# A change to a kernel

A Trainium2 kernel in raw Bass. Each change is traced through the code before it is run; then its result is given, and at the end why.

## The inputs

From the reference program:

~~~python
kernel_name = 'mk_seq_preln_d1_jaxref_r8_38cda3'
_drawn_inputs = setup_inputs
def setup_inputs(seed: int=0):
    np.random.seed(seed)
    _w = jnp.asarray
    def _L0_attn_setup():
        import jax, jax.numpy as jnp
        import numpy as np
        HEADS, D_MODEL, D_V = (16, 128, 64)
        D_K = D_MODEL // HEADS
        key = jax.random.key(seed)
        k1, k2, k3, k4, k5 = jax.random.split(key, 5)
        B, T = (2, 256)
        s = 1.0 / np.sqrt(D_MODEL)
        return {'x': jax.random.normal(k1, (B, T, D_MODEL), dtype=jnp.float32), 'Wq': jax.random.normal(k2, (D_MODEL, HEADS * D_K), dtype=jnp.float32) * s, 'Wk': jax.random.normal(k3, (D_MODEL, HEADS * D_K), dtype=jnp.float32) * s, 'Wv': jax.random.normal(k4, (D_MODEL, HEADS * D_V), dtype=jnp.float32) * s, 'Wo': jax.random.normal(k5, (HEADS * D_V, D_MODEL), dtype=jnp.float32) * (1.0 / np.sqrt(HEADS * D_V))}
    _L0_attn_in = _L0_attn_setup()
    def _L0_ffn_setup():
        import jax, jax.numpy as jnp
        import numpy as np
        NUM_EXPERTS = 8
        EXPERT_CAPACITY = 2.0
        key = jax.random.key(seed)
        k1, k2, k3, k4 = jax.random.split(key, 4)
        B, T, C, H, E = (4, 512, 128, 512, NUM_EXPERTS)
        x = jax.random.normal(k1, (B, T, C), jnp.float32)
        gate_w = jax.random.normal(k2, (C, E), jnp.float32) * 0.02
        w1 = jax.random.normal(k3, (E, C, H), jnp.float32) * 0.02
        w2 = jax.random.normal(k4, (E, H, C), jnp.float32) * 0.02
        return {'x': x, 'gate_w': gate_w, 'w1': w1, 'w2': w2}
    _L0_ffn_in = _L0_ffn_setup()
    _d = {'L0_attn_x': _L0_attn_in['x'], 'L0_attn_Wq': _L0_attn_in['Wq'], 'L0_attn_Wk': _L0_attn_in['Wk'], 'L0_attn_Wv': _L0_attn_in['Wv'], 'L0_attn_Wo': _L0_attn_in['Wo'], 'L0_ffn_gate_w': _L0_ffn_in['gate_w'], 'L0_ffn_w1': _L0_ffn_in['w1'], 'L0_ffn_w2': _L0_ffn_in['w2']}
    _x0 = _d['L0_attn_x']
    _d['L0_attn_x'] = jax.random.normal(jax.random.fold_in(jax.random.key(seed), 1), (16, 256, 128), dtype=_x0.dtype)
    del _x0
    return _d
def setup_inputs(seed=0):
    import zlib
    import numpy as np
    out = dict(_drawn_inputs(seed))
    spreads = {}
    factors = {'L0_ffn_gate_w': 5.358, 'L0_ffn_w1': 4.79, 'L0_ffn_w2': 4.711}
    for name, (base, spread) in spreads.items():
        noise = np.random.default_rng([zlib.crc32(name.encode()), seed]).standard_normal(out[name].shape)
        drawn = base * np.exp(spread * noise) if base else spread * noise
        out[name] = jnp.asarray(drawn.astype(out[name].dtype))
    for name, factor in factors.items():
        out[name] = (out[name] * factor).astype(out[name].dtype)
    return out
~~~

## The kernel

This version passes the check below. Parts that the changes do not touch are left out, as marked.

~~~python
import numpy as np
import concourse.bass as bass
from concourse import mybir
from contextlib import ExitStack
F32 = mybir.dt.float32
F32R = mybir.dt.float32r
BF16 = mybir.dt.bfloat16
U32 = mybir.dt.uint32
ALU = mybir.AluOpType
ACT = mybir.ActivationFunctionType
AX = mybir.AxisListType
P = 128
B, T, D = 16, 256, 128
TB = T // P
H, DK, DV = 16, 8, 64
HG = 4
G = H // HG
ROWS = P // HG
HALF = P // 2
UNITS = B * G
E, FF = 8, 512
CAP = 2 * T // E
HC = FF // P
EPS = 1e-5
MASKED = -1e30
RING = 2
EP = E // 2
QB = 4
LB = 2
LOADS = B // LB
LAST = B - QB
PASS = B // 2
STATIC = 10
# ... lines 34 to 39 stand in the diff
TOPS_BEHIND = {3: range(0, 6), 4: range(10, 15)}
LAST_PLACES_AT = 12
GATHERED_AT = {1: (5,), 2: (6,), 3: (7,), 8: (12,), 9: (13,), 10: (14,), 11: (15,)}
def has(index, n):
    return not isinstance(index, int) or 0 <= index < n
def await_count(engine, sem, count):
    if not isinstance(count, int) or count > 0:
        engine.wait_ge(sem, count)
# ... lines 48 to 52 left out
def f32(ap):
    return ap.bitcast(F32)
def block_kernel(nc, x, w_q, w_k, w_v, w_o, gate_w, w1, w2, out):
    x_tiles = x.rearrange("b (t p) d -> p (b t) d", p=P)
    out_tiles = out.rearrange("b (t p) d -> p (b t) d", p=P)
    with ExitStack() as ctx:
        def sb(name, shape, dt=F32, scope=ctx):
            return scope.enter_context(nc.sbuf_tensor(name, shape, dt))
        def ps(name, shape):
            return ctx.enter_context(nc.psum_tensor(name, shape, F32))
# ... lines 63 to 69 stand in the diff
        gate_sb = sb("gate_sb", [P, E])
        neg_half = sb("neg_half", [P, TB])
# ... lines 72 to 86 left out
        shifted = sb("shifted", [P, PASS * TB, E])
        total = sb("total", [P, PASS * TB])
        inv_total = sb("inv_total", [P, PASS * TB])
        probs = sb("probs", [P, TB, PASS, E])
# ... lines 91 to 93 left out
        top8 = sb("top8", [HALF, CAP // 8, 8])
        top_at = sb("top_at", [HALF, CAP // 8, 8], U32)
        tok_row = sb("tok_row", [HALF, CAP], BF16)
        tok_twice = sb("tok_twice", [HALF, 2, CAP])
        prob_twice = sb("prob_twice", [HALF, 2, CAP])
        slot_tok = sb("slot_tok", [P, EP, B])
# ... lines 100 to 106 stand in the diff
        with ExitStack() as early:
            def sa(name, shape, dt=F32):
                return sb(name, shape, dt, early)
            k_diag_even = sa("k_diag_even", [P, G, HG, T], F32R)
            k_diag = [k_diag_even, sa("k_diag_odd", [P, G, HG, T], F32R)]
            qT = [sa(f"qT{r}", [P, G, T], F32R) for r in range(RING)]
# ... lines 113 to 130 left out
            wo_sb = sa("wo_sb", [P, H * DV // P, D])
# ... lines 132 to 137 left out
            xn1 = sa("xn1", [P, TB, D])
            early_end = nc.sbuf_base
        w1_hi = sb("w1_hi", [P, E, FF], F32R)
        xin = [[sb(f"xin_hi{r}", [P, E, QB, CAP], F32R), sb(f"xin_lo{r}", [P, E, QB, CAP], F32R)] for r in range(RING)]
# ... lines 142 to 153 stand in the diff
        s0_ps = ps("s0_ps", [P, HG, P])
        s1_ps = ps("s1_ps", [P, HG, T])
        t_ps = [ps(f"t_ps{r}", [P, 512]) for r in range(RING)]
        ctx_ps = ps("ctx_ps", [P, 2, T])
        misc_ps = [ps(f"misc_ps{r}", [P, 512]) for r in range(RING)]
        pick_ps = [misc_ps[0][:, :].rearrange("p (e s) -> p e s", e=E),
                   s0_ps[:, :, :].rearrange("p i (a s) -> p (i a) s", a=2)]
        h_ps = [s1_ps[:, 2 * r:2 * r + 2, :] for r in range(RING)]
        y_ps = t_ps[1][:, :].rearrange("p (q d) -> p q d", q=QB)
        side_ps = t_ps[0]
        out_ps = ctx_ps[:, :, :].rearrange("p t (a d) -> p t a d", a=2)
        last_out_ps = [to.rearrange("p (t a d) -> p t a d", t=TB, a=2)
                       for to in (misc_ps[0][:, :], s0_ps[:, :, :].rearrange("p i q -> p (i q)"),
                                  t_ps[0][:, :], misc_ps[1][:, :])]
        last_place = [half for part in (xin_hi[0], xin_lo[0]) for half in
                      (part[:, 0:EP, :, :].rearrange("p e q s -> p e (q s)"),
                       part[:, EP:E, :, :].rearrange("p e q s -> p e (q s)"))]
# ... lines 171 to 178 stand in the diff
            return place[b % RING][:, :, :] if b < LAST else last_place[b - LAST]
        XPARTS = (0, 1, 4, 8, 12, 16)
# ... lines 181 to 208 left out
        qk_loaded = sem("qk_loaded")
# ... lines 210 to 217 left out
        filled0 = sem("filled0")
# ... lines 219 to 225 left out
        ctx_ready = sem("ctx_ready")
        wo_done = sem("wo_done")
        x1_ready = sem("x1_ready")
# ... lines 229 to 240 left out
        w2_loaded = sem("w2_loaded")
# ... lines 242 to 256 left out
        pick_done = sem("pick_done")
        xin_hi_ready = sem("xin_hi_ready")
# ... lines 259 to 264 stand in the diff
        y_lo_ready = sem("y_lo_ready")
        place_ready = sem("place_ready")
        out_done = sem("out_done")
        out_hi_added = sem("out_hi_added")
        out_ready = sem("out_ready")
        stored = sem("stored")
        QK_STORES = 16 * 8
        QK_LOADS = 16 * (1 + HG)
# ... lines 273 to 286 left out
        def at(u, units):
            return isinstance(u, int) and u in units
        block = ctx.enter_context(nc.Block())
        @block.sync
        def _(sp):
            def load_x(i):
                part = slice(XPARTS[i] * TB, XPARTS[i + 1] * TB)
                sp.dma_start(x_all[:, part, :], x_tiles[:, part, :]).then_inc(x_loaded[i], 16)
            def load_rows(b, groups, loaded, heads=range(HG)):
                sp.dma_start(f32(qT[b % RING][:, groups, :]),
                             q_rows.rearrange("(j i) r d t -> (i r d) j t", j=G)[:, groups, :]).then_inc(loaded, 16)
                for i in heads:
                    sp.dma_start(f32(k_diag[b % RING][i * ROWS:(i + 1) * ROWS, groups, i, :]),
                                 k_rows.rearrange("(j i) r d t -> i (r d) j t", j=G)[i][:, groups, :]).then_inc(loaded, 16)
            w2_parts = w2.rearrange("e (k p) c -> p e k c", p=P)
            load_x(0)
            sp.dma_start(wv_raw[:, :], w_v).then_inc(wv_loaded, 16)
            load_x(1)
            sp.dma_start(wo_sb[:, :, :], w_o.rearrange("(c p) n -> p c n", p=P)).then_inc(wo_loaded, 16)
            sp.dma_start(gate_sb[:, :], gate_w).then_inc(wo_loaded, 16)
            for b in range(B):
                sp.wait_ge(qk_hi_done, b + 1)
                await_count(sp, qk_loaded, QK_LOADS * b)
# ... lines 310 to 312 left out
                sp.wait_ge(qk_lo_done, b + 1)
# ... lines 314 to 316 left out
                sp.wait_ge(qk_stored, QK_STORES * (b + 1))
                if b < RING:
                    sp.wait_ge(zeroed[b], 3 + b)
                await_count(sp, s1_done, G * (b - 1))
# ... lines 321 to 327 left out
                if b == 4:
                    sp.dma_start(w1_raw[:, :, :], w1.rearrange("e c h -> c e h")).then_inc(w1_loaded, 16)
                if b == 6:
                    sp.dma_start(w2_first[:, :, :, :], w2_parts[:, 0:EP, :, :]).then_inc(w2_loaded, 16)
            rows = tok_rows.rearrange("(b e) s -> b (e s)", e=E)
            def store_toks(p):
                part = slice(p * HALF, (p + 1) * HALF)
                sp.wait_ge(row_ready[p], 1)
                sp.dma_start(tok_rows[part, :], tok_row[:, :]).then_inc(row_stored, 16)
                sp.wait_ge(row_stored, 16 * (p + 1))
            def load_toks(i):
                await_count(sp, pick_ready, (i - 1) * LB)
                if i < RING:
                    sp.wait_ge(qk_done, B)
                    sp.wait_ge(xT_done, B)
                    sp.wait_ge(w_lo, 3)
                sp.dma_start(toks[i % RING][:, :, :],
# ... lines 345 to 348 left out
            sp.wait_ge(ctx_done, UNITS - G)
            sp.dma_start(w2_rest[:, :, :, :], w2_parts[:, EP:E, :, :]).then_inc(w2_loaded, 16)
            for i in range(RING, LOADS // 2):
                load_toks(i)
# ... lines 353 to 361 stand in the diff
            nc.gpsimd.memset(ident[:, :], 0.0).then_inc(consts, 1)
# ... lines 363 to 367 left out
            for m in (ident, ident_bf):
# ... lines 369 to 384 left out
            def half_products():
# ... lines 386 to 394 left out
                for at in (HALF - 1, P - 1):
                    nc.gpsimd.affine_select(out=half_masks[:, 1, :], in_=half_masks[:, 1, :], compare_op=ALU.not_equal,
                                            fill=MASKED, base=-at, pattern=[[0, HALF]], channel_multiplier=1).then_inc(halves, 1)
                    nc.gpsimd.affine_select(out=half_rows[:, 1, lower], in_=half_rows[:, 1, lower], compare_op=ALU.not_equal,
                                            fill=1.0, base=-at, pattern=[[0, HALF]], channel_multiplier=1).then_inc(halves, 1)
                    nc.gpsimd.affine_select(out=half_rows[:, 1, upper], in_=half_rows[:, 1, upper], compare_op=ALU.not_equal,
                                            fill=0.0, base=-at, pattern=[[0, HALF]], channel_multiplier=1).then_inc(halves, 1)
                    pool.wait_ge(halves, 7 if at < HALF else 10)
# ... lines 403 to 412 left out
            def split_w1(e):
# ... lines 414 to 419 stand in the diff
                    if j == 1 and has(b + 2, B):
# ... lines 421 to 423 left out
                    if has(u, UNITS):
                        pool.wait_ge(inv0, u + 1)
                        await_count(pool, t_done, (u - 1) * 3)
# ... lines 427 to 430 left out
                    if has(u, UNITS):
                        pool.wait_ge(inv1, u + 1)
                        nc.gpsimd.tensor_tensor(
# ... lines 434 to 439 stand in the diff
            norm1_scale(0)
# ... lines 441 to 443 left out
            for j in range(1, G):
# ... lines 445 to 453 left out
            norm_scale(B - 2)
# ... lines 455 to 465 stand in the diff
            act.dma_start(wqk_raw[:, 1, :], w_k).then_inc(wqk_loaded, 16)
            act.wait_ge(wqk_loaded, 32)
            for w in range(2):
                nc.scalar.activation(wqk_hi[:, w, :], wqk_raw[:, w, :], ACT.Copy,
                                     scale=(DK ** -0.5 if w == 0 else 1.0)).then_inc(w_hi, 1)
            def zero_keys(r, j, done):
                act.wait_ge(consts, 4)
                nc.scalar.activation(k_diag[r][:, j, :, :].rearrange("p i t -> p (i t)"),
                                     eps_sb[:, 0:1].broadcast_to([P, HG * T]), ACT.Copy, scale=0.0).then_inc(done, 1)
            def repeat_weights():
                act.wait_ge(w_hi, 2)
                for w in range(2):
                    nc.scalar.activation(own_w_hi[:, w, :].rearrange("p (i r d) -> p i r d", i=HG, r=4),
                                         bcast(f32(wqk_hi[:, w, 0:HG * DK]).rearrange("p (i d) -> p i d", i=HG), 2, 4),
                                         ACT.Copy).then_inc(own_w, 1)
            def split_norms(b, par, source=misc_ps[0]):
                act.wait_ge(xT_done, b + 1)
                nc.scalar.activation(xT_hi[par][:, :], source[:, 0:T], ACT.Copy).then_inc(xT_hi_done, 1)
            def split_qk(b):
                act.wait_ge(qk_done, b + 1)
                await_count(act, qk_stored, QK_STORES * b)
                nc.scalar.activation(qk_hi[:, :, :], misc_ps[0][:, :].rearrange("p (a t) -> p a t", a=2),
                                     ACT.Copy).then_inc(qk_hi_done, 1)
            def copy_values(w, q, vb, source=misc_ps[0]):
                act.wait_ge(v_done, w + 1)
                await_count(act, ctx_done, w - q - G)
                nc.scalar.activation(v_sb[vb][:, q % 2, (q // 2) * 512:(q // 2 + 1) * 512],
                                     source[:, :], ACT.Copy).then_inc(v_ready, 1)
# ... lines 494 to 499 left out
            def copy_turned(w, rm):
                act.wait_ge(t_done, w * 3 + 1)
                await_count(act, ctx_done, w - 1)
                nc.scalar.activation(probT[rm][:, 0:512], t_ps[rm][:, :], ACT.Copy).then_inc(t_act, 1)
            def copy_turned_late(w, rm):
                act.wait_ge(t_done, w * 3 + 2)
                nc.scalar.activation(probT[rm][:, 512:1024], t_ps[1 - rm][:, :], ACT.Copy).then_inc(t_act, 1)
            def copy_xg(b):
                act.wait_ge(xn2_ready, b + 1)
                nc.scalar.activation(xg_hi[:, bass.ds(b * TB, TB), :], xn2[:, :, :], ACT.Copy).then_inc(xg_hi_done, 1)
            def split_w1(ep):
                pair = slice(2 * ep, 2 * ep + 2)
                if ep == 0:
                    act.wait_ge(w1_loaded, 16)
                    act.wait_ge(s1_done, UNITS - G)
                    act.wait_ge(s0_done, UNITS - G)
                nc.scalar.activation(w1_hi[:, pair, :], w1_raw[:, pair, :], ACT.Copy).then_inc(w1_hi_done, 1)
# ... lines 517 to 519 left out
            def copy_xin(b):
# ... lines 521 to 524 left out
                await_count(act, h_done, (b // QB - 1) * 16)
                nc.scalar.activation(xin_hi[b // QB % RING][:, :, b % QB, :], pick_ps[b % RING],
# ... lines 527 to 534 stand in the diff
                    act.wait_ge(ctx_done, UNITS)
                    act.wait_ge(t_done, 3 * UNITS)
                await_count(act, out_done, (m // QB - 1) * QB)
                nc.scalar.activation(y_parts[m // QB % RING][:, :, m % EP, 0, :], y_sb[m % RING][:, :, :],
                                     ACT.Copy).then_inc(y_hi_ready, 1)
            def batch(b, par):
                for j in range(G):
                    u = b * G + j
                    r1, r2, rm = (j + 1) % RING, j % RING, (j + 1) % RING
                    if has(u + 1, UNITS):
                        act.wait_ge(max0, u + 2)
                        await_count(act, normed, u * 2)
# ... lines 547 to 574 left out
            nc.scalar.activation(wv_hi[:, :], wv_raw[:, :], ACT.Copy).then_inc(w_hi, 1)
# ... lines 576 to 586 left out
            for i in range(2, HG):
                act.dma_start(f32(k_diag[0][i * ROWS:(i + 1) * ROWS, 1:G, i, :]),
                              k_rows.rearrange("(j i) r d t -> i (r d) j t", j=G)[i][:, 1:G, :]).then_inc(qk_loaded, 16)
# ... lines 590 to 593 left out
            copy_values(1, 1, 0, misc_ps[1])
            batches(act, batch)
            copy_turned(63, 1)
# ... lines 597 to 602 stand in the diff
                split_w1(ep)
            for n in range(B + 2):
# ... lines 605 to 607 left out
                if n < B:
                    if n == 0:
                        act.wait_ge(v_done, UNITS)
# ... lines 611 to 617 stand in the diff
                        gelu(n, k)
                        if k == 1:
# ... lines 620 to 625 left out
                        if n == 2 and k == 3:
                            weights(1)
                            nc.scalar.activation(holds_gelu[:, :], eps_sb[:, 0:1], ACT.Gelu)
# ... lines 629 to 633 left out
        def _(dve):
# ... lines 635 to 649 left out
            def split_qk_weights():
                dve.wait_ge(w_hi, 2)
                nc.vector.scalar_tensor_tensor(out=wqk_lo[:, 0, :], in0=wqk_raw[:, 0, :], scalar=DK ** -0.5,
                                               in1=f32(wqk_hi[:, 0, :]), op0=ALU.mult, op1=ALU.subtract).then_inc(w_lo, 1)
                nc.vector.tensor_tensor(wqk_lo[:, 1, :], wqk_raw[:, 1, :], f32(wqk_hi[:, 1, :]),
                                        ALU.subtract).then_inc(w_lo, 1)
# ... lines 656 to 688 left out
            def norm1(b):
                dve.wait_ge(rstd1_done, b + 1)
                await_count(dve, xT_done, b)
                norm(xn1, lambda tb: x_all[:, b * TB + tb, :], mv1, rstd1, xn1_ready)
            def split_norms(b, par, source=misc_ps[0]):
                dve.wait_ge(xT_hi_done, b + 1)
                nc.vector.tensor_tensor(xT_lo[par][:, :], source[:, 0:T], f32(xT_hi[par][:, :]),
                                        ALU.subtract).then_inc(xT_ready, 1)
            def split_qk(b):
                dve.wait_ge(qk_hi_done, b + 1)
                nc.vector.tensor_tensor(qk_lo[:, :, :], misc_ps[0][:, :].rearrange("p (a t) -> p a t", a=2),
                                        f32(qk_hi[:, :, :]), ALU.subtract).then_inc(qk_lo_done, 1)
            def add_x(b):
                tiles = bass.ds(b * TB, TB)
                dve.wait_ge(wo_done, (b + 1) * G)
                nc.vector.tensor_tensor(x_all[:, tiles, :], misc_ps[1][:, 0:T].rearrange("p (t d) -> p t d", t=TB),
                                        x_all[:, tiles, :], ALU.add).then_inc(x1_ready, 1)
# ... lines 706 to 759 left out
            def top_round(p, s):
                k, part = s // 3, s % 3
# ... lines 762 to 771 left out
            def tops(p):
                dve.wait_ge(found[p], CAP // 8)
# ... lines 774 to 781 left out
            def slots(p):
                dve.wait_ge(twiceT_done[p], 1)
                for to, at_ in ((slot_tok, T), (slot_prob, T + HALF)):
                    by_pair = side_ps[:, at_:at_ + HALF].rearrange("p (b ep h) -> p h ep b", b=PASS, h=2)
                    for half in range(2):
                        rows = slice(half * CAP, (half + 1) * CAP)
                        nc.vector.tensor_copy(to[rows, :, p * PASS:(p + 1) * PASS],
                                              by_pair[rows, half, :, :]).then_inc(slots_ready[p], 1)
            def picks(b):
# ... lines 791 to 795 left out
                await_count(dve, pick_done, b - 1)
# ... lines 797 to 800 left out
            def split_xin(b):
# ... lines 802 to 804 left out
                await_count(dve, h_done, (b // QB - 1) * 16)
                nc.vector.tensor_tensor(xin_lo[b // QB % RING][:, :, b % QB, :], pick_ps[b % RING],
                                        f32(xin_hi[b // QB % RING][:, :, b % QB, :]), ALU.subtract).then_inc(xin_lo_ready, 1)
# ... lines 808 to 811 left out
            def placing(b):
# ... lines 813 to 819 left out
                for ep in range(EP):
                    last = nc.vector.tensor_scalar(place_of(b)[:, ep, :], col_no[:, :],
                                                   slot_tok[:, ep, b:b + 1], None, ALU.is_equal)
                last.then_inc(place_ready, 1)
            def add_out(b):
                tiles = slice(b * TB, (b + 1) * TB)
                dve.wait_ge(out_done, b + 1)
                nc.vector.tensor_tensor(x_all[:, tiles, :], out_ps_of(b)[:, :, 0, :], x_all[:, tiles, :],
                                        ALU.add).then_inc(out_hi_added, 1)
# ... lines 829 to 834 stand in the diff
                if m == 0:
                    dve.wait_ge(normed, 2 * UNITS)
# ... lines 837 to 842 stand in the diff
                    r1, r2, rm = (j + 1) % RING, j % RING, (j + 1) % RING
# ... lines 844 to 852 left out
                    if has(u + 2, UNITS) and has(u + 1, UNITS):
                        nc.vector.tensor_copy(s0_ps[:, :, :], bcast(causal[:, :], 1, HG)).then_inc(filled0, 1)
# ... lines 855 to 926 left out
            nc.vector.tensor_tensor(wv_lo[:, :], wv_raw[:, :], f32(wv_hi[:, :]), ALU.subtract).then_inc(w_lo, 1)
# ... lines 928 to 932 left out
            nc.vector.tensor_copy(s0_ps[:, :, :], bcast(causal[:, :], 1, HG)).then_inc(filled0, 1)
# ... lines 934 to 957 left out
            for n in range(B + 2):
# ... lines 959 to 977 left out
                if LAST_PLACES_AT <= n < LAST_PLACES_AT + QB:
                    dve.wait_ge(h_done, 4 * LAST)
# ... lines 980 to 992 stand in the diff
                    take_gathered(b)
# ... lines 994 to 998 left out
                if has(b, LAST):
                    add_out(b)
                b = {4: -1, 5: 1}.get(n, n - 3)
                if has(b, LAST):
                    await_count(dve, out_done, b - 1)
                    placing(b)
            for b in range(LAST, B):
                add_out(b)
        @block.tensor
        def _(pe):
# ... lines 1009 to 1034 left out
            def first_scores(q, kb):
                nc.tensor.matmul(s0_ps[:, :, :], qT[kb][:, q, 0:P], k_diag[kb][:, q, :, 0:P], start=False, stop=True,
                                 skip_group_check=True).then_inc(s0_done, 1)
# ... lines 1038 to 1049 left out
            def turn(w, rm):
# ... lines 1051 to 1053 left out
                for f in range(2):
                    await_count(pe, *((t_act, w * 2) if f == 0 else (t_dve, w)))
# ... lines 1056 to 1067 left out
            def contexts(w, g, vb, r):
# ... lines 1069 to 1071 left out
                await_count(pe, ctx_ready, w)
# ... lines 1073 to 1106 left out
            def turn_tops(p):
                pe.wait_ge(twice_ready[p], 2)
                nc.tensor.transpose(side_ps[:, T:T + HALF], tok_twice[:, :, :].rearrange("p h s -> p (h s)"), ident[0:HALF, 0:HALF])
                nc.tensor.transpose(side_ps[:, T + HALF:T + P], prob_twice[:, :, :].rearrange("p h s -> p (h s)"),
                                    ident[0:HALF, 0:HALF]).then_inc(twiceT_done[p], 1)
            def gather(b):
# ... lines 1113 to 1115 left out
                await_count(pe, xin_lo_ready, b - 1)
# ... lines 1117 to 1121 left out
            def hidden(n, k):
                quarter = n // QB
                if k == 0:
                    if n < EP:
                        pe.wait_ge(w1_ready, 2 * n + 2)
                    pe.wait_ge(xin_hi_ready, (quarter + 1) * QB)
                    pe.wait_ge(xin_lo_ready, (quarter + 1) * QB)
                    if n == 0:
                        pe.wait_ge(exp1, UNITS)
                e = 2 * (n % EP) + k // 2
                await_count(pe, h_ready, 4 * n + k - 1)
                for c in range(2):
# ... lines 1134 to 1136 left out
                    to = h_ps[k % 2][:, c, :]
                    nc.tensor.matmul(to, w1_hi[:, e, at_], xh, start=True, stop=False)
# ... lines 1139 to 1158 stand in the diff
                    for ep in pairs:
                        last = nc.tensor.matmul(out_ps_of(b)[:, tb, :, :], place_of(b)[:, ep, tb * P:(tb + 1) * P],
                                                y_parts[b // QB % RING][:, b % QB, ep, :, :],
# ... lines 1162 to 1167 stand in the diff
                    r1, r2, rm = (j + 1) % RING, j % RING, (j + 1) % RING
                    if has(u + 1, UNITS):
                        await_count(pe, exp1, u + 1)
                        second_scores((j + 1) % G, par if j < 3 else 1 - par)
                    if has(u - 2, UNITS):
                        w, g = u - 2, (j - 2) % G
                        vb = par if j >= 2 else 1 - par
                        contexts(w, g, vb, r2)
                    if j == 2 and has(b + 2, B):
                        await_count(pe, v_ready, u + 2)
                        turn_first_norms(b + 2)
                    if j == 3 and has(b + 2, B):
                        pe.wait_ge(xT_ready, b + 3)
                        await_count(pe, v_ready, u + 2)
# ... lines 1182 to 1190 left out
                    if j == 1 and has(b - 2, B):
                        pe.wait_ge(xn2_ready, b - 1)
                        pe.wait_ge(v_ready, u + 2 if has(u + 1, UNITS) else UNITS)
                        await_count(pe, gate_ready, b - 2 if has(b - 3, B) else 0)
                        turn_norms(b - 2, misc_ps[0])
                    if has(u - 3, UNITS):
                        w, g = u - 3, (j - 3) % G
                        pe.wait_ge(ctx_ready, w + 1)
                        if g == 0:
                            await_count(pe, x1_ready, b)
# ... lines 1201 to 1205 left out
                    if at(u, (62,)):
                        gather(0)
# ... lines 1208 to 1213 stand in the diff
                        if at(u, (0,)):
                            pe.wait_ge(qk_lo_done, 2)
                        if at(u, (44,)):
                            pe.wait_ge(rounds[0], 1)
                        if j == 0:
                            await_count(pe, gate_ready, b - 2 if has(b - 3, B) else 0)
                        if j == 1:
                            await_count(pe, x2T_ready, b - 1 if has(b - 2, B) else 0)
                        if j == 2 and has(b + 2, B):
                            pe.wait_ge(xT_ready, b + 3)
# ... lines 1224 to 1234 stand in the diff
            pe.wait_ge(xT_ready, 1)
            queries_keys(0)
# ... lines 1237 to 1239 left out
            first_scores(0, 0)
            pe.wait_ge(halves, 10)
            second_scores(0, 0)
            turn_first_norms(1, misc_ps[1])
# ... lines 1244 to 1251 left out
            pe.wait_ge(qk_loaded, QK_LOADS)
            pe.wait_ge(filled0, 1)
# ... lines 1254 to 1258 left out
            pe.wait_ge(ctx_ready, 62)
# ... lines 1260 to 1265 left out
            pe.wait_ge(ctx_ready, 63)
# ... lines 1267 to 1272 left out
            pe.wait_ge(ctx_ready, 64)
            project(63, 3, 1)
            hidden(0, 3)
            pe.wait_ge(gate_ready, B - 2)
            pe.wait_ge(slots_ready[0], 4)
# ... lines 1278 to 1284 stand in the diff
                    hidden(n, 0)
                    hidden(n, 1)
# ... lines 1287 to 1289 left out
                for b in GATHERED_AMID.get(n, ()):
                    gather(b)
# ... lines 1292 to 1302 stand in the diff
                    turn_tops(1)
                if n == 3:
                    pe.wait_ge(gate_ready, B)
                    turn_probs(1, side_ps[0:HALF, 0:T])
                if n == 1:
# ... lines 1308 to 1340 stand in the diff
        arrays[f"in_{name}"] = a
        aps.append(nc.dram_tensor(f"in_{name}", a.shape, mybir.dt.from_np(a.dtype), kind="ExternalInput").ap())
    result = nc.dram_tensor("out_0", [B, T, D], F32, kind="ExternalOutput").ap()
# ... lines 1344 to 1346 left out
~~~

## The check

Each version is built for the chip and then run in the instruction-level simulator with its race detector on. The run must end, and the outputs must be finite and agree with the reference within bounds. A version can fail by a data race, a semaphore race, a deadlock, NaN or inf, wrong values, a read of memory that it has not written, or a refusal by the build. The simulator fills memory that was never written with NaN and refuses most reads of bytes that still belong to an earlier tile.

## Change 1, to the kernel above

~~~diff
--- before.py
+++ after.py
@@ -34,6 +34,7 @@
 GATHERED_AMID = {7: (8, 9)}
 GATHERED_AFTER = {7: (10, 11)}
 SPLIT_UNITS = (60, 61, 62)
+W2_UNITS = tuple(range(47, 55))
 W1_UNITS = (59, 60, 61, 62)
 TOP_UNITS = {**{u: (u - 45,) for u in range(45, 56)}, **{u: tuple(range(11 + 3 * (u - 56), 14 + 3 * (u - 56))) for u in range(56, 60)}}
 TOPS_AHEAD = {4: range(6, 10), 5: range(15, 23)}
@@ -63,7 +64,11 @@
         def sem(name):
             return ctx.enter_context(nc.semaphore(name))
         x_all = sb("x_all", [P, B * TB, D])
+        with nc.sbuf_tensor("h_raw", [P, RING, 2, QB * CAP], F32) as h_raw:
+            pass
         xg_hi = sb("xg_hi", [P, B * TB, D], F32R)
+        with nc.sbuf_tensor("y_turned", [P, RING, QB, 2 * CAP], F32) as y_turned:
+            pass
         xg_lo = sb("xg_lo", [P, B * TB, D], F32R)
         gate_logit = sb("gate_logit", [P, B * TB, E])
         ident = sb("ident", [P, P])
@@ -100,7 +105,10 @@
         slot_prob = sb("slot_prob", [P, EP, B])
         tok_no = sb("tok_no", [P, TB])
         col_no = sb("col_no", [P, T], BF16)
-        w2_first = sb("w2_first", [P, EP, HC, D])
+        with nc.sbuf_tensor("w2_first", [P, EP, HC, D], F32) as w2_first:
+            pass
+        w2_first_lo = sb("w2_first_lo", [P, EP, HC, D], F32R)
+        w2_first_hi = sb("w2_first_hi", [P, EP, HC, D], F32R)
         with nc.sbuf_tensor("w1_raw", [P, E, FF], F32) as w1_raw:
             pass
         w1_lo = sb("w1_lo", [P, E, FF], F32R)
@@ -142,12 +150,16 @@
         xin_hi, xin_lo = [pair[0] for pair in xin], [pair[1] for pair in xin]
         y_sb = [sb(f"y_sb{r}", [P, QB, D]) for r in range(RING)]
         y_parts = [sb(f"y_parts{r}", [P, QB, EP, 2, D], F32R) for r in range(RING)]
-        w2_rest = sb("w2_rest", [P, EP, HC, D])
-        hT = [sb(f"hT{r}", [P, 2, HC, QB * CAP]) for r in range(RING)]
+        with nc.sbuf_tensor("w2_rest", [P, EP, HC, D], F32) as w2_rest:
+            pass
+        w2_rest_lo = sb("w2_rest_lo", [P, EP, HC, D], F32R)
+        h_hi = sb("h_hi", [P, 4, 2, QB * CAP], F32R)
+        h_lo = sb("h_lo", [P, 4, 2, QB * CAP], F32R)
         place = [sb(f"place{r}", [P, EP, T], F32R) for r in range(RING)]
         pick = [sb(f"pick{r}", [P, TB, E * CAP], F32R) for r in range(RING)]
         toks = [sb(f"toks{r}", [P, LB, E * CAP], BF16) for r in range(RING)]
         assert nc.sbuf_base == early_end
+        w2_rest_hi = sb("w2_rest_hi", [P, EP, HC, D], F32R)
         q_rows = nc.dram_tensor("q_rows", [H, 4, DK, T], F32).ap()
         k_rows = nc.dram_tensor("k_rows", [H, 4, DK, T], F32).ap()
         tok_rows = nc.dram_tensor("tok_rows", [P, CAP], BF16).ap()
@@ -171,8 +183,13 @@
         own_w_hi, own_w_lo = [k_diag[1][:, 0, k, :].rearrange("p (w c) -> p w c", w=2) for k in range(2)]
         own_hi = k_diag[1][:, 0, 2:4, :]
         own_ps = misc_ps[1][:, :].rearrange("p (w t) -> p w t", w=2)
-        def w2_of(e):
+        yT_ps = misc_ps[1][:, :].rearrange("p (h q s) -> p h q s", h=2, q=QB)
+        def w2_hi_of(e):
+            return w2_first_hi[:, e, :, :] if e < EP else w2_rest_hi[:, e - EP, :, :]
+        def w2_raw_of(e):
             return w2_first[:, e, :, :] if e < EP else w2_rest[:, e - EP, :, :]
+        def w2_lo_of(e):
+            return w2_first_lo[:, e, :, :] if e < EP else w2_rest_lo[:, e - EP, :, :]
         def out_ps_of(b):
             return out_ps if b < LAST else last_out_ps[b - LAST]
         def place_of(b):
@@ -259,6 +276,11 @@
         xin_lo_ready = sem("xin_lo_ready")
         h_done = sem("h_done")
         h_ready = sem("h_ready")
+        h_lo_ready = sem("h_lo_ready")
+        w2_hi_done = sem("w2_hi_done")
+        w2_ready = sem("w2_ready")
+        yT_done = sem("yT_done")
+        yT_ready = sem("yT_ready")
         y_done = sem("y_done")
         y_ready = sem("y_ready")
         y_hi_ready = sem("y_hi_ready")
@@ -353,9 +375,9 @@
             store_toks(1)
             for i in range(LOADS // 2, LOADS):
                 load_toks(i)
-            with sp.Fori(0, B) as b:
+            for b in range(B):
                 sp.wait_ge(out_ready, b + 1)
-                sp.dma_start(out_tiles[:, bass.ds(b * TB, TB), :], x_all[:, bass.ds(b * TB, TB), :]).then_inc(stored, 16)
+                sp.dma_start(out_tiles[:, b * TB:(b + 1) * TB, :], x_all[:, b * TB:(b + 1) * TB, :]).then_inc(stored, 16)
             sp.wait_ge(stored, 16 * B)
         @block.gpsimd
         def _(pool):
@@ -414,6 +436,24 @@
                 pool.wait_ge(w1_hi_done, e // 2 + 1)
                 nc.gpsimd.tensor_tensor(w1_lo[:, e, :], w1_raw[:, e, :], f32(w1_hi[:, e, :]),
                                         ALU.subtract).then_inc(w1_ready, 1)
+            def split_w2(e, step):
+                if step == 0:
+                    pool.wait_ge(w2_loaded, 16)
+                    nc.gpsimd.tensor_copy(w2_first_hi[:, e, :, :], w2_first[:, e, :, :]).then_inc(w2_hi_done, 1)
+                else:
+                    pool.wait_ge(w2_hi_done, e + 1)
+                    nc.gpsimd.tensor_tensor(w2_lo_of(e), w2_raw_of(e), f32(w2_hi_of(e)),
+                                            ALU.subtract).then_inc(w2_ready, 1)
+            def split_h(n, k):
+                pool.wait_ge(h_ready, 4 * n + k + 1)
+                await_count(pool, yT_done, 2 * n - 1 + k // 2)
+                nc.gpsimd.tensor_tensor(h_lo[:, k, :, :], h_raw[:, k % RING, :, :], f32(h_hi[:, k, :, :]),
+                                        ALU.subtract).then_inc(h_lo_ready, 1)
+            def split_y(m):
+                parts = y_parts[m // QB % RING]
+                pool.wait_ge(y_hi_ready, m + 1)
+                nc.gpsimd.tensor_tensor(parts[:, :, m % EP, 1, :], y_sb[m % RING][:, :, :],
+                                        f32(parts[:, :, m % EP, 0, :]), ALU.subtract).then_inc(y_lo_ready, 1)
             def batch(b, par):
                 for j in range(G):
                     u, r = b * G + j, j % RING
@@ -434,6 +474,8 @@
                             probn[r][:, HG * P:].rearrange("p (i k) -> p i k", i=HG),
                             prob[r][:, HG * P:].rearrange("p (i k) -> p i k", i=HG),
                             bcast(inv[:, r, 1, :], 2, T), ALU.mult).then_inc(normed, 1)
+                    if at(u, W2_UNITS):
+                        split_w2(*divmod(u - W2_UNITS[0], 2))
                     if at(u, SPLIT_UNITS):
                         split_w1(u - SPLIT_UNITS[0])
             mask_shapes()
@@ -455,11 +497,14 @@
             for e in range(4, E):
                 split_w1(e)
             norm_scale(B - 1)
-            for m in range(B):
-                parts = y_parts[m // QB % RING]
-                pool.wait_ge(y_hi_ready, m + 1)
-                nc.gpsimd.tensor_tensor(parts[:, :, m % EP, 1, :], y_sb[m % RING][:, :, :],
-                                        f32(parts[:, :, m % EP, 0, :]), ALU.subtract).then_inc(y_lo_ready, 1)
+            for e in range(EP, E):
+                split_w2(e, 1)
+            for n in range(B + 1):
+                for k in range(4):
+                    if k == 2 and has(n - 2, B):
+                        split_y(n - 2)
+                    if n < B:
+                        split_h(n, k)
         @block.scalar
         def _(act):
             act.dma_start(wqk_raw[:, 0, :], w_q).then_inc(wqk_loaded, 16)
@@ -527,8 +572,15 @@
                                      ACT.Copy).then_inc(xin_hi_ready, 1)
             def gelu(n, k):
                 act.wait_ge(h_done, 4 * n + k + 1)
-                nc.scalar.activation(hT[n % RING][:, k // 2, 2 * (k % 2):2 * (k % 2) + 2, :],
-                                     h_ps[k % 2], ACT.Gelu).then_inc(h_ready, 1)
+                await_count(act, h_lo_ready, 4 * n + k - 1)
+                nc.scalar.activation(h_raw[:, k % RING, :, :], h_ps[k % 2], ACT.Gelu)
+                await_count(act, yT_done, 2 * n - 1 + k // 2)
+                nc.scalar.activation(h_hi[:, k, :, :], h_ps[k % 2], ACT.Gelu).then_inc(h_ready, 1)
+            def split_w2(e):
+                if e == EP:
+                    act.wait_ge(w2_loaded, 32)
+                    act.wait_ge(w2_hi_done, EP)
+                nc.scalar.activation(w2_hi_of(e), w2_raw_of(e), ACT.Copy).then_inc(w2_hi_done, 1)
             def split_y(m):
                 act.wait_ge(y_ready, m + 1)
                 if m == 0:
@@ -597,6 +649,8 @@
             copy_xin(2)
             copy_turned_late(63, 1)
             copy_xin(3)
+            for e in range(EP, E):
+                split_w2(e)
             nc.scalar.activation(holds_gelu[:, :], eps_sb[:, 0:1], ACT.Gelu)
             copy_xg(B - 2)
             for ep in range(len(W1_UNITS), EP):
@@ -611,7 +665,6 @@
                     if n == 1:
                         act.wait_ge(wo_done, UNITS)
                         act.wait_ge(qk_stored, QK_STORES * B)
-                    await_count(act, y_done, n - 1)
                     for k in range(4):
                         if k == 2 and has(m, B):
                             split_y(m)
@@ -829,6 +882,11 @@
                 dve.wait_ge(out_hi_added, b + 1)
                 nc.vector.tensor_tensor(x_all[:, tiles, :], out_ps_of(b)[:, :, 1, :], x_all[:, tiles, :],
                                         ALU.add).then_inc(out_ready, 1)
+            def copy_y(m):
+                dve.wait_ge(yT_done, 2 * (m + 1))
+                await_count(dve, y_done, m - 1)
+                nc.vector.tensor_copy(y_turned[:, m % RING, :, :].rearrange("p q (h s) -> p h q s", h=2),
+                                      yT_ps).then_inc(yT_ready, 1)
             def scale_y(m):
                 dve.wait_ge(slots_ready[m // QB * QB // PASS], 4)
                 dve.wait_ge(y_done, m + 1)
@@ -837,6 +895,13 @@
                 await_count(dve, y_lo_ready, m - 1)
                 chances = slot_prob[:, m % EP, m // QB * QB:(m // QB + 1) * QB]
                 nc.vector.tensor_tensor(y_sb[m % RING][:, :, :], y_ps, bcast(chances, 2, D), ALU.mult).then_inc(y_ready, 1)
+            def split_last_y():
+                m = B - 1
+                parts = y_parts[m // QB % RING]
+                dve.wait_ge(y_hi_ready, m + 1)
+                dve.wait_ge(y_lo_ready, m)
+                nc.vector.tensor_tensor(parts[:, :, m % EP, 1, :], y_sb[m % RING][:, :, :],
+                                        f32(parts[:, :, m % EP, 0, :]), ALU.subtract).then_inc(y_lo_ready, 1)
             def batch(b, par):
                 for j in range(G):
                     u = b * G + j
@@ -980,13 +1045,17 @@
                     placing(LAST + n - LAST_PLACES_AT)
                 m = n - 1
                 if has(m, B):
-                    scale_y(m)
+                    copy_y(m)
                 if n == 1:
                     copy_x2T(B - 1, side_ps)
                 if n == 3:
                     copy_probs(1, side_ps[0:HALF, 0:T])
                 for s in TOPS_BEHIND.get(n, ()):
                     top_round(1, s)
+                if has(m, B):
+                    scale_y(m)
+                if m == B - 1:
+                    split_last_y()
                 if n == 7:
                     picks(PASS + 4)
                 for b in GATHERED_AFTER.get(n, ()):
@@ -1139,20 +1208,29 @@
                     nc.tensor.matmul(to, w1_hi[:, e, at_], xl, start=False, stop=False)
                     last = nc.tensor.matmul(to, w1_lo[:, e, at_], xh, start=False, stop=True)
                 last.then_inc(h_done, 1)
-            def expert_out(m):
-                pe.wait_ge(h_ready, 4 * (m + 1))
+            def expert_out(m, half):
+                e = 2 * (m % EP) + half
+                pe.wait_ge(h_lo_ready, 4 * m + 2 * half + 2)
                 if m < EP:
-                    pe.wait_ge(w2_loaded, 16 * (m // 2 + 1))
+                    pe.wait_ge(w2_ready, e + 1)
+                if half == 0:
+                    if m == 0:
+                        pe.wait_ge(x1_ready, B)
+                    await_count(pe, yT_ready, m)
+                for c in range(HC):
+                    hi, lo = [part[:, 2 * half + c // 2, c % 2, :] for part in (h_hi, h_lo)]
+                    for w, h in ((w2_hi_of, hi), (w2_hi_of, lo), (w2_lo_of, hi)):
+                        last = nc.tensor.matmul(misc_ps[1][:, half * QB * CAP:(half + 1) * QB * CAP], w(e)[:, c, :], h,
+                                                start=(c == 0 and h is hi and w is w2_hi_of),
+                                                stop=(c == HC - 1 and w is w2_lo_of))
+                last.then_inc(yT_done, 1)
+            def turn_y(m):
+                pe.wait_ge(yT_ready, m + 1)
                 if m == 0:
                     pe.wait_ge(t_dve, UNITS)
                 await_count(pe, y_ready, m)
                 for q in range(QB):
-                    for c in range(HC):
-                        for half in range(2):
-                            last = nc.tensor.matmul(y_ps[half * CAP:(half + 1) * CAP, q, :],
-                                                    hT[m % RING][:, half, c, q * CAP:(q + 1) * CAP],
-                                                    w2_of(2 * (m % EP) + half)[:, c, :],
-                                                    start=(c == 0), stop=(c == HC - 1))
+                    last = nc.tensor.transpose(y_ps[:, q, :], y_turned[:, m % RING, q, :], ident[:, :])
                 last.then_inc(y_done, 1)
             def out_product(b, pairs):
                 for tb in range(TB):
@@ -1162,6 +1240,13 @@
                                                 start=(ep == 0 and (b < LAST or tb == 0)), stop=(ep == EP - 1),
                                                 skip_group_check=b >= LAST)
                 return last
+            def add_up(b):
+                pe.wait_ge(place_ready, b + 1)
+                pe.wait_ge(y_lo_ready, (b // QB + 1) * EP)
+                if b == 0:
+                    pe.wait_ge(ctx_ready, UNITS)
+                await_count(pe, out_ready, b)
+                out_product(b, range(EP)).then_inc(out_done, 1)
             def batch(b, par):
                 for j in range(G):
                     u = b * G + j
@@ -1208,6 +1293,11 @@
                     if at(u, (63,)):
                         gather(1)
                     if has(u + 2, UNITS):
+                        if j == 2:
+                            pe.wait_ge(qk_loaded, QK_LOADS * (b + 2))
+                        await_count(pe, filled0, u + 2)
+                        first_scores((j + 2) % G, par if j < 2 else 1 - par)
+                    if has(u + 2, UNITS):
                         w, q = u + 2, (j + 2) % G
                         xb = par if j < 2 else 1 - par
                         await_count(pe, v_ready, w)
@@ -1224,11 +1314,6 @@
                         if j == 3 and has(b + 2, B):
                             pe.wait_ge(qk_lo_done, b + 3)
                         values(q, xb)
-                    if has(u + 2, UNITS):
-                        if j == 2:
-                            pe.wait_ge(qk_loaded, QK_LOADS * (b + 2))
-                        await_count(pe, filled0, u + 2)
-                        first_scores((j + 2) % G, par if j < 2 else 1 - par)
             turn_first_norms(0)
             pe.wait_ge(w_hi, 2)
             pe.wait_ge(w_lo, 2)
@@ -1278,7 +1363,8 @@
             pe.wait_ge(xn2_ready, B - 1)
             turn_norms(B - 2, side_ps)
             gather(4)
-            for n in range(1, B + 2):
+            expert_out(0, 0)
+            for n in range(1, B + 1):
                 for b in GATHERED_AT.get(n, ()):
                     gather(b)
                 if has(n, B):
@@ -1292,11 +1378,14 @@
                 if n == 2:
                     pe.wait_ge(x2T_ready, B)
                     gate(B - 1, side_ps)
-                if has(n - 1, B):
-                    expert_out(n - 1)
+                b = n - 5
+                if n == B:
+                    add_up(b)
+                expert_out(n - 1, 1)
                 if has(n, B):
                     hidden(n, 2)
                     hidden(n, 3)
+                    turn_y(n - 1)
                 for b in GATHERED_AFTER.get(n, ()):
                     gather(b)
                 if n == 6:
@@ -1308,33 +1397,30 @@
                     pe.wait_ge(gate_ready, B - 1)
                     pe.wait_ge(xn2_ready, B)
                     turn_norms(B - 1, side_ps)
-                b = n - 5
-                if has(b, LAST):
-                    pe.wait_ge(place_ready, b + 1)
-                    pe.wait_ge(y_lo_ready, (b // QB + 1) * EP)
-                    if b == 0:
-                        pe.wait_ge(ctx_ready, UNITS)
-                    await_count(pe, out_ready, b)
-                    out_product(b, range(EP)).then_inc(out_done, 1)
+                if n < B and has(b, LAST):
+                    add_up(b)
+                if has(n, B):
+                    expert_out(n, 0)
             pe.wait_ge(xin_hi_ready, B)
             pe.wait_ge(xin_lo_ready, B)
             pe.wait_ge(slots_ready[1], 4)
             pe.wait_ge(x1_ready, B)
             pe.wait_ge(y_lo_ready, B - 1)
             pe.wait_ge(place_ready, B)
-            for b in range(LAST, B - 2):
+            for b in range(LAST, LAST + 2):
                 out_product(b, range(EP - 1))
+            turn_y(B - 1)
+            out_product(LAST + 2, range(EP - 1))
             pe.wait_ge(y_lo_ready, B)
-            for b in range(LAST, B - 2):
+            for b in range(LAST, LAST + 3):
                 out_product(b, [EP - 1]).then_inc(out_done, 1)
-            for b in range(B - 2, B):
-                out_product(b, range(EP)).then_inc(out_done, 1)
+            out_product(B - 1, range(EP)).then_inc(out_done, 1)
 INPUTS = ["L0_attn_x", "L0_attn_Wq", "L0_attn_Wk", "L0_attn_Wv", "L0_attn_Wo",
           "L0_ffn_gate_w", "L0_ffn_w1", "L0_ffn_w2"]
 def kernel(**inputs):
     import concourse.bacc as bacc
     from concourse.bass_utils import run_bass_kernel_spmd
-    nc = bacc.Bacc("TRN2", target_bir_lowering=False, num_devices=1)
+    nc = bacc.Bacc("TRN2", target_bir_lowering=False, num_devices=1, dynamic_dma_scratch_size=512)
     arrays, aps = {}, []
     for name in INPUTS:
         a = np.ascontiguousarray(inputs[name])
~~~

### Trace

1. Hunks in order.
 - `W2_UNITS` is 47..54.
 - `h_raw` aliases the head of `xg_hi`, and `y_turned` aliases the head of `xg_lo`.
 - `w2_first` becomes raw, aliased by `w2_first_lo`; `w2_first_hi` is added.
 - `w2_rest` becomes raw, aliased by `w2_rest_lo`. `h_hi`/`h_lo` replace `hT`. `w2_rest_hi` is allocated past `early_end`.
 - `yT_ps` views `misc_ps[1]`, and five semaphores are new.
 - SP's output loop is unrolled.
 - Pool gains `split_w2`, `split_h`, and `split_y` for m up to 14.
 - ACT: `gelu` writes twice, `split_w2` is added, and the `y_done` wait goes.
 - DVE gains `copy_y` and `split_last_y`; `scale_y` moves later.
 - PE: `expert_out` is halved, `turn_y` and `add_up` are added, `first_scores` moves before `values`, and the tail is reordered.
 - DMA scratch is set to 512.

2. Layout. CAP is 64 and QB*CAP is 256. `hT` was 2 x 8192 B; `h_hi` and `h_lo` are 4*2*256*4 = 8192 B each. `w2_rest_lo` equals the old `w2_rest`. The late region still sums to 16384+32768+4096+32768+8192+16384+8192+8192+4096 = 131072 B, so `assert nc.sbuf_base == early_end` holds as before. Growth is `w2_first_hi` 8192 plus `w2_rest_hi` 8192, 16384 B. Scratch, 16 KiB by the Trainium skill's SBUF page, falls to 512 B and returns 15872. The total cannot be formed from the printed lines. No printed line issues a DMA from Pool, so the small ring has no visible user.

3. Does `h_raw` hit live `xg_hi` bytes? It takes 2*2*256*4 = 4096 B, which is 8 tiles of 512 B: batches 0..3 exactly. `gelu(0,0)` waits `h_done` 1, and `hidden(0,0)` waits `xin_hi_ready` and `xin_lo_ready` 4, hence gathers 0..3. `y_turned` is 2*4*128*4 = 4096 B, the same batches of `xg_lo`, written only after `yT_done` 2. Both are dead bytes by then.

4. W2 split. Units 47/48 give (0,0)/(0,1) and 53/54 give (3,0)/(3,1). The copy waits `w2_loaded` 16. The second load waits `ctx_done` 60, which needs Pool's later `normed`, so it cannot fill that count. The subtract waits `w2_hi_done` e+1 and writes over raw at equal addresses, elementwise. ACT waits `w2_loaded` 32 and `w2_hi_done` 4 before experts 4..7, so one semaphore with two producers stays ordered. Pool's step 1 for 4..7 waits 5..8. PE waits `w2_ready` e+1 for m<4, e = 0..7, before any first read.

5. `h_lo` occupies old `hT1`. ACT used to write that at n=1 after `wo_done` 64 and `qk_stored`; Pool now writes it at n=0 without those waits. Can `project(63,3,1)` still be reading `ctxT[1]` there? Pool reaches `split_h(0,0)` only after `norm_scale(B-1)`, which needs batch 15's residual, made by `add_x`: `dve.wait_ge(wo_done, (b + 1) * G)`, 64. SP waits `qk_stored` before each of its own loads that the scores need. The chain covers both old waits.

6. That chain could instead deadlock. `hidden(0,2)` and `hidden(0,3)` need `h_ready` 1 and 2. `gelu(0,0)` and `gelu(0,1)` need `h_lo_ready` -1 and 0. Neither needs Pool's `split_h`, so PE reaches project 63. `gelu(0,2)` needs `h_lo_ready` 1, reachable afterwards.

7. Ring counts, i = 4n+k. `gelu` waits `h_lo_ready` i-1, so the reader of that `h_raw` slot, i-2, is done. `h_hi[k]` and `h_lo[k]` were last read by `expert_out(n-1,k//2)`, increment 2(n-1)+k//2+1 = 2n-1+k//2, exactly the awaited value. `h_ready` sits on the second activation; ScalarE is strict FIFO by the Trainium skill's PSUM page, and the raw write precedes it.

8. PE n=1. `hidden(1,0)` needs `h_ready` 3. `expert_out(0,1)` needs `h_lo_ready` 4. `hidden(1,2)` needs `gelu(1,0)`, which needs `yT_done` 1, already issued by `expert_out(0,0)`. `turn_y(0)` needs `copy_y(0)`, i.e. `yT_done` 2, also issued. At n=9, `add_up(4)` needs `y_lo_ready` 8: `split_y(7)` runs at Pool n=9, k=2, after `split_h(9,1)`, needing `yT_done` 17 from `expert_out(8,0)` at PE n=8. Every edge points backward.

9. DVE n=3 does `copy_probs(1)` before `scale_y(2)`. PE issues `turn_probs(1)` at n=3 possibly after `turn_y(2)`, which needs `yT_ready` 3 and `y_ready` 2; both are earlier on DVE. No cycle.

10. Maths in `expert_out`. k = 2*half+c//2 matches `h_hi[:, 2 * half + c // 2, c % 2, :]`. The output is [D, 256] at column half*256 of one bank. `start` on half 1 clears bits only, not finished half 0 data. Half 0 of m+1 awaits `yT_ready` m+1, so DVE's read is finished. `copy_y` reorders (h q s) to q,(h s), and the fp32 transpose gives rows (h s), as `y_parts` expects. The three products are hi*hi, hi*lo and lo*hi. `misc_ps[1]` is first taken after `x1_ready` 16.

11. Tail. Pool makes `y_lo_ready` 15; DVE waits 15, then makes 16. `out_product` 12 and 13 use ep 0..2, covered by 15, in `misc_ps[0]` and `s0_ps`. Batch 15 uses `misc_ps[1]` after `turn_y(15)`, which waited `yT_ready` 16. ACT's m=15 comes at n=17 and needs `scale_y(15)`, issued before `split_last_y`.

12. `add_up(11)` at n=16 now precedes `expert_out(15,1)` and awaits `out_ready` 11, that is `add_out(10)`. `copy_y(15)` at DVE n=16 waits `yT_done` 32. If `add_out` ran at offset n-6, this would lock. With n-5, `add_out(10)` falls at DVE n=15 and all is well. The mapping line is left out; it is not decided here.

13. The moved `first_scores` keeps its own waits, `qk_loaded` and `filled0` u+2. Nothing printed makes the fill depend on `values` of the same unit, though lines 844-852 are left out. Its bank `s0_ps` is not the values bank.

14. Weighing. No printed line shows a fault. The leftover risks are a deadlock at step 12 or 13 and SBUF space at step 2. The riskiest new access is Pool's early write of `h_lo` over old attention buffers, closed by `dve.wait_ge(wo_done, (b + 1) * G)` ahead of `norm_scale(B - 1)`. The forecast is a pass.

Verdict before the run: it passes the check (chance of passing: 77 in 100).

### Result

The version deadlocked.

~~~text
DeadlockException: Deadlock detected!
simulate(): machine quiescent with 7 timeline(s) still parked — deadlock:
  Core 0: DVE waits for PE, PE waits for DVE.
  The program has branches, so an instruction said to be still to come may never run.
  Core 0: DVE is stuck at I-4386 (TensorTensor, kernel.py:880): out_done (Sem212) is 2 and must be >= 3. PE I-7842 (Matmult, kernel.py:1238) would add 1, but comes 8 instructions after I-7834, where PE is stuck; 13 more instructions would add to it.
  Core 0: PE is stuck at I-7834 (EventSemaphore, just before kernel.py:1238): place_ready (Sem211) is 4 and must be >= 12. DVE I-4394 (TensorScalarPtr, kernel.py:874) would add 1, but comes 6 instructions after I-4386, where DVE is stuck; 11 more instructions would add to it.
  Core 0: ACT is stuck at I-2490 (EventSemaphore, just before kernel.py:571): pick_done (Sem197) is 12 and must be >= 13. PE I-7862 (Matmult, kernel.py:1188) would add 1, but comes 26 instructions after I-7834, where PE is stuck; 3 more instructions would add to it.
  Core 0: SP is stuck at I-376 (DMACopy, kernel.py:380): out_ready (Sem214) is 2 and must be >= 3. DVE I-4388 (TensorTensor, kernel.py:883) would add 1, but comes 1 instruction after I-4386, where DVE is stuck; 13 more instructions would add to it.
  Core 0: PL is stuck at I-1002 (EventSemaphore, just before kernel.py:450): h_ready (Sem201) is 32 and must be >= 33. ACT I-2496 (Activation, kernel.py:578) would add 1, but comes 4 instructions after I-2490, where ACT is stuck; 31 more instructions would add to it.
~~~

## Trying a fix

PE is parked on `place_ready` >= 12, the first wait of `add_up(11)`, while DVE needs `out_done` 3, which `add_up(2)` should supply. Batch 2 belongs to n = 7, since b = n - 5. The change moved `b = n - 5` ahead of `for b in GATHERED_AFTER.get(n, ()):`. At n = 7 that loop gathers 10 and 11 and leaves `b` at 11, so `if n < B and has(b, LAST):` admits 11 < 12 and calls `add_up(11)`. DVE cannot get past `add_out(2)` to its later placings, hence `place_ready` stays at 4. The repair must take the batch number from n at the late call. The `n == B` call needs no change: no printed line rebinds `b` between its assignment and that call.

~~~diff
--- before.py
+++ after.py
@@ -1398,6 +1398,6 @@
                     pe.wait_ge(xn2_ready, B)
                     turn_norms(B - 1, side_ps)
-                if n < B and has(b, LAST):
-                    add_up(b)
+                if n < B and has(n - 5, LAST):
+                    add_up(n - 5)
                 if has(n, B):
                     expert_out(n, 0)
~~~

At n = 7 PE now runs `add_up(2)`: `place_ready` 3 is already there, `out_done` becomes 3, and DVE goes on. The stuck DVE count also places `add_out(2)` at n = 7, so `add_out(10)` likely falls at 15 and `add_up(11)` at n = 16 can pass. No count or buffer changes. The risk is a race or a second lock in the later quarters or the reordered tail, which this run never reached. Chance of passing: 81 in 100.

The patched version passed the check.

The pass confirms that taking the batch number from `n` at the late call removes the deadlock, and that the later quarters and the tail, not reached before, hold as well. The patched version was not run on a chip. The patch cures the fault: PE issues the product of batch 2 in its own trip. It adds no wait and gives up no part of the change. The forecast's "likely" for `add_out(10)` rests on left-out lines. The fault could also be mended by setting `b = n - 5` again after the gathers.

## Why change 1 failed

A Python `for` leaves its target bound to the last item, so the value which that same name held before the loop is lost wherever the loop has at least one item; this is plain Python. Before the change `b = n - 5` stood after the gathers, directly above its use. The semaphore cycle is in the program itself, so a chip would likely hang too (not run); the Trainium skill's page on debugging hangs lists unsatisfiable waits as a usual cause.

The trace in hindsight. Step 12 examined `add_up` only at n=16, where `b = n - 5` stands just before the call and no loop intervenes. The other call was traced only at n=9, in step 8, where `GATHERED_AFTER` has no entry and `b` is still 4. It was taken for granted that `b` meant n-5 there on every trip. Step 1 listed `add_up` without noting that the assignment had moved above a loop using the same name. Running the trip n=7, the only key of `GATHERED_AFTER`, would have shown the wrong batch from printed lines alone.

Step 8's "Every edge points backward" is false for the failing program as a whole: it rested on n=1 and n=9. Step 14's "No printed line shows a fault" is wrong as well. It named a deadlock risk at step 12, but for another reason, the offset of `add_out`. The message fits n-5, and the patched version got through that trip.

To carry over. When a change moves an assignment earlier in an unrolled Python loop, list every inner `for` that reuses the name before its last read, and run the trips in which that inner loop is not empty.
